# A change to a kernel

A Trainium2 kernel in raw Bass. Each change is traced through the code before it is run; then its result is given, and at the end why.

## The inputs

From the reference program:

~~~python
kernel_name = 'mk_seq_postln_d1_jaxref_r4_d61c99'
~~~

The reference program's inputs, by name, type and shape:

~~~text
L0_attn_x: float32 [8, 1024, 512]
L0_attn_wq: float32 [512, 512]
L0_attn_wk: float32 [512, 512]
L0_attn_wv: float32 [512, 512]
L0_attn_wout: float32 [512, 512]
L0_attn_lambda_q1: float32 [64]
L0_attn_lambda_q2: float32 [64]
L0_attn_lambda_k1: float32 [64]
L0_attn_lambda_k2: float32 [64]
L0_attn_subln_weight: float32 [128]
L0_ffn_gate_w: float32 [64, 512]
L0_ffn_w1: float32 [64, 352, 512]
L0_ffn_w2: float32 [64, 512, 352]
L0_ffn_w3: float32 [64, 352, 512]
L0_ffn_sw1: float32 [704, 512]
L0_ffn_sw2: float32 [512, 704]
L0_ffn_sw3: float32 [704, 512]
~~~

## The kernel

This version passes the check below. Parts that the changes do not touch are left out, as marked.

~~~python
import itertools
from contextlib import ExitStack
import numpy as np
import concourse.bass as bass
from concourse import mybir
F32 = mybir.dt.float32
F32R = mybir.dt.float32r
BF16 = mybir.dt.bfloat16
I32 = mybir.dt.int32
U32 = mybir.dt.uint32
ALU = mybir.AluOpType
ACT = mybir.ActivationFunctionType
AX = mybir.AxisListType
P = 128
BATCH, SEQ, DIM = 8, 1024, 512
TOKENS = BATCH * SEQ
KD = DIM // P
HALF = 64
SUBS = DIM // HALF
HEADS = SUBS // 2
VD = 2 * HALF
FREQ = HALF // 2
GROUP = P // FREQ
LAMBDA_INIT = 0.8 - 0.6 * float(np.exp(-0.3 * 12))
SCALE = 1.0 / (128**-0.5)
EPS = 1e-5
EXPERTS, TOPK, CAP, INTER = 64, 6, 128, 352
SHARED = 704
CHUNK = 512
DMA = 16
FULL = SHARED // P
REST = SHARED - FULL * P
UNITS = FULL + 1
GROUPS = TOKENS // CHUNK
TT = CHUNK // P
HT = -(-INTER // P)
FRONT = 2
assert REST == HALF
class Stage:
    def __init__(self, nc, name):
        self.nc, self.name, self.stack = nc, name, ExitStack()
    def __enter__(self):
        return self
    def __exit__(self, *error):
        return self.stack.__exit__(*error)
    def sbuf(self, name, shape, dt=F32):
        return self.stack.enter_context(self.nc.sbuf_tensor(f"{self.name}_{name}", shape, dt))
    def psum(self, name, shape, dt=F32):
        return self.stack.enter_context(self.nc.psum_tensor(f"{self.name}_{name}", shape, dt))
    def sem(self, name):
        return self.stack.enter_context(self.nc.semaphore(f"{self.name}_{name}"))
def split_product(nc, out, lhs, rhs, first, last):
    nc.tensor.matmul(out, lhs[0], rhs[0], start=first, stop=False)
    nc.tensor.matmul(out, lhs[0], rhs[1], start=False, stop=False)
    return nc.tensor.matmul(out, lhs[1], rhs[0], start=False, stop=last)
class SharedNet:
# ... lines 57 to 80 left out
    def load_x(self, sp, g, i, dst):
        sp.dma_start(
            dst.rearrange("p (t w) -> p t w", t=TT).bitcast(F32),
            self.x1_parts[bass.ds(g * TT, TT)].rearrange("t p w -> p t w")).then_inc(self.xt_in[i], DMA)
    def load_weights(self, sp, step):
        if step < 2:
            sp.dma_start(self.w13_raw, self.sw13_t[:, step * SHARED : (step + 1) * SHARED].rearrange("(k p) n -> p k n", p=P)).then_inc(self.shared_w13_in, DMA)
        elif step == 2:
            sp.dma_start(self.w2_raw, self.sw2_t[0 : 3 * P, :].rearrange("(k p) n -> p k n", p=P)).then_inc(self.shared_w2_in, DMA)
        else:
            sp.dma_start(self.w2_raw[:, 0:2, :], self.sw2_t[3 * P : 5 * P, :].rearrange("(k p) n -> p k n", p=P)).then_inc(self.shared_w2_in, DMA)
            for top in (0, REST):
                sp.dma_start(self.w2_raw[top : top + REST, 2, :], self.sw2_t[FULL * P : SHARED, :]).then_inc(self.shared_w2_in, DMA)
    def weights_of(self, i, step):
        if step < 2:
            return self.sw13[i][:, :, step * SHARED : (step + 1) * SHARED]
        return self.sw2[i][:, 3 * (step - 2) : 3 * (step - 2) + 3, :]
    def weights_high(self, act, step):
        if step < 2:
            act.wait_ge(self.shared_w13_in, DMA * (step + 1))
        else:
            act.wait_ge(self.shared_w2_in, DMA * (1, 4)[step - 2])
        self.nc.scalar.copy(self.weights_of(0, step), self.w13_raw if step < 2 else self.w2_raw).then_inc(self.split_hi, 1)
    def weights_low(self, dve, step):
        dve.wait_ge(self.split_hi, step + 1)
        raw = self.w13_raw if step < 2 else self.w2_raw
        self.nc.vector.tensor_tensor(self.weights_of(1, step), raw, self.weights_of(0, step).bitcast(F32), ALU.subtract).then_inc(self.split_lo, 1)
    def up(self, pe, g, u, mark, xt):
        if u >= 2 and mark != ";":
            pe.wait_ge(self.hid_done, UNITS * g + u + 1)
        parts = xt.rearrange("p (t l c w) -> p t l c w", t=TT, l=2, c=KD)
        tiles = [(0, u), (1, FULL + u)] if u < FULL else [(0, 2 * FULL)]
        for ab, tile in tiles[0:1] if mark == ":" else tiles[1:2] if mark == ";" else tiles:
            for c in range(KD):
                cols = slice(tile * P, tile * P + P)
                last = split_product(self.nc, self.ps_ab[u % 2][:, ab, :], (self.sw13[0][:, c, cols], self.sw13[1][:, c, cols]), (parts[:, :, 0, c, :], parts[:, :, 1, c, :]), c == 0, c == KD - 1)
        if mark != ":":
            last.then_inc(self.up_done, 1)
    def down(self, pe, dst, t, mark):
        toks = slice(t * P, t * P + P)
        half = FULL // 2
        for c in range(half) if mark == ":" else range(half, FULL) if mark == ";" else range(FULL):
            split_product(self.nc, dst, (self.hid_hi[:, c, toks], self.hid_lo[:, c, toks]), (self.sw2[0][:, c, :], self.sw2[1][:, c, :]), c == 0, False)
        if mark == ":":
            return
        self.nc.tensor.matmul(dst, self.hid_hi[:, FULL, toks], self.sw2[0][:, FULL, :], start=False, stop=False)
        self.nc.tensor.matmul(dst, self.hid_hi[:, FULL, toks], self.sw2[1][:, FULL, :], start=False, stop=True).then_inc(self.z_done, 1)
# ... lines 128 to 140 left out
    def act_piece(self, act, g, piece):
        if piece[0] != "z" and piece[1:] != ":":
            self.act_unit(act, g, int(piece[0]))
    def act_unit(self, act, g, u):
        n = UNITS * g + u
        w = P if u < FULL else REST
        act.wait_ge(self.up_done, n + 1 + UNITS)
        act.wait_ge(self.hid_done, n + 1)
        self.nc.scalar.activation(self.silu[u % 2][0:w, :], self.ps_ab[u % 2][0:w, 0, :], ACT.Silu).then_inc(self.silu_done, 1)
        act.wait_ge(self.hid_done, n + 3)
        if u == 0:
            act.wait_ge(self.z_done, TT * (g + 1))
        self.nc.scalar.copy(self.hid_hi[0:w, u, :], self.hid[u % 2][0:w, :]).then_inc(self.hid_hi_done, 1)
    def dve_piece(self, dve, g, piece):
        if piece[-1] == ":":
            return
        if piece[0] == "z":
            t = int(piece[1])
            self.z_copy(dve, g, t, self.ps_ab[t // 2][:, t % 2, :])
        else:
            self.dve_hid(dve, g, int(piece[0]))
            self.dve_hid_low(dve, g, int(piece[0]))
    def z_copy(self, dve, g, t, src):
        dve.wait_ge(self.z_done, TT * g + t + 1 + TT)
        dve.wait_ge(self.z_free, TT * g + t + 1)
        self.nc.vector.tensor_copy(self.z_buf[t][:], src).then_inc(self.z_read, 1)
    def dve_hid(self, dve, g, u):
        dve.wait_ge(self.silu_done, UNITS * g + u + 1)
        if u < FULL:
            self.nc.vector.tensor_tensor(self.hid[u % 2], self.ps_ab[u % 2][:, 1, :], self.silu[u % 2], ALU.mult).then_inc(self.hid_done, 1)
        else:
            self.nc.vector.tensor_tensor(self.hid[u % 2][0:REST, :], self.ps_ab[u % 2][REST:P, 0, :], self.silu[u % 2][0:REST, :], ALU.mult).then_inc(self.hid_done, 1)
    def dve_hid_low(self, dve, g, u):
        low, w = (self.hid_lo[:, u, :], P) if u < FULL else (self.hid_hi[REST:P, u, :], REST)
        dve.wait_ge(self.hid_hi_done, UNITS * g + u + 1)
        self.nc.vector.tensor_tensor(low, self.hid[u % 2][0:w, :], self.hid_hi[0:w, u, :].bitcast(F32), ALU.subtract).then_inc(self.hid_lo_done, 1)
    def add_z(self, pool, g, t):
        pool.wait_ge(self.z_read, TT * g + t + 1 + TT)
        pool.sem_inc(self.held, 1)
        self.nc.gpsimd.dma_start(self.total[bass.ds(g * CHUNK + t * P, P), :], self.z_buf[t][:], accum_op=ALU.add).then_inc(self.z_added, DMA)
def project(nc, x_t, w_qk, w_v, rope_plain, rope_cross, q_parts, k_parts, v_parts):
    x_view = x_t.rearrange("(k p) t -> p k t", p=P)
    with Stage(nc, "proj") as st:
# ... lines 184 to 217 left out
        PAIRS = 2 * SUBS // GROUP
        VT = CHUNK // P
        chunks = 2 * BATCH
        with nc.Block() as block:
# ... lines 222 to 286 left out
            def _(dve):
# ... lines 288 to 295 left out
                def qk_low(c, m):
                    dve.wait_ge(hi_done, PAIRS * c + m + 1)
                    nc.vector.tensor_tensor(out_lo[m % 2][:], turned[m % 2][:], out_hi[m % 2][:].bitcast(F32), ALU.subtract).then_inc(lo_done, 1)
                def v_low(c, m):
                    dve.wait_ge(v_hi_done, VT * c + m + 1)
                    nc.vector.tensor_tensor(v_out[m % 2][:, :, 1, :], ps_v[m % 2][:], v_out[m % 2][:, :, 0, :].bitcast(F32), ALU.subtract).then_inc(v_lo_done, 1)
                with dve.Fori(0, BATCH) as b:
                    for half in range(2):
# ... lines 304 to 306 left out
                        for m in range(PAIRS):
# ... lines 308 to 319 left out
                            dve.wait_ge(qk_read, n + 3)
                            nc.vector.tensor_tensor(turned[i][:], by_real[i][:], by_imag[i][:], ALU.add).then_inc(turned_done, 1)
                            if m:
                                qk_low(c, m - 1)
# ... lines 324 to 358 left out
def attend(nc, sh, q_parts, k_parts, v_parts, x, lambdas, subln, w_out, gate_t, ident_in, before_in, empty_slots, x1, x1_parts, total, slots, load_experts):
    TILES = SEQ // P
    QT = 4
    QUADS = 2 * HEADS
    STEPS = QUADS * QT
    DIFF, TURN, LOW, VALUE, BACK, SQUARE, OUT, GATE, ROUTE, HIT, PLACE, SLOT = 1, 2, 3, 6, 9, 10, 24, 28, 30, 31, 32, 36
    VALUE_TILES = [(0, 1, 2, 3), (4, 5, 6), (7,)]
    HALF_TILES = TILES // 2
    LOADS_QK = 8
    BIG = 1.0e6
    with Stage(nc, "att") as st:
# ... lines 370 to 405 left out
        before = st.sbuf("before", [P, P], BF16)
# ... lines 407 to 434 left out
        hit = st.sbuf("hit", [P, TOPK, EXPERTS])
        hit3 = st.sbuf("hit3", [P, TOPK // 2, EXPERTS])
        hit2 = st.sbuf("hit2", [P, EXPERTS])
        mask = st.sbuf("mask", [P, EXPERTS], BF16)
        mask_seen = st.sbuf("mask_seen", [P, EXPERTS], BF16)
        routed = st.sbuf("routed", [P, 2 * EXPERTS])
        hit_pos = st.sbuf("hit_pos", [P, TOPK, EXPERTS])
# ... lines 442 to 454 left out
        LOGITS, POS = slice(0, EXPERTS), slice(EXPERTS, 2 * EXPERTS)
# ... lines 456 to 477 left out
        route_step, chosen_done, hit_step, mask_done = (st.sem(n) for n in ("route_step", "chosen_done", "hit_step", "mask_done"))
        pos_done, routed_done, seen_done, hit_pos_done, pos_k_done = (st.sem(n) for n in ("pos_done", "routed_done", "seen_done", "hit_pos_done", "pos_k_done"))
        slot_step, slot_done, token_done, entry_free = (st.sem(n) for n in ("slot_step", "slot_done", "token_done", "entry_free"))
        scattered = [st.sem(f"scattered{i}") for i in range(QT)]
        SETUP_POOL, SETUP_DVE = 6, 8
        ROUTE_STEPS, HIT_STEPS, SLOT_STEPS, RMS_STEPS, LN_STEPS = 4, 3, 4, 4, 3
        SCATTER = DMA * TOPK
        TILES_ALL = TOKENS // P
        LOADS = {2: 0, 4: 1, 5: 2, 7: 3}
        SPLITS = {3: 0, 5: 1, 6: 2, 8: 3}
        PIECES = ["0:", "0;", "1:", "1;", "2:", "2;", "3:", "3;", "4:", "4;", "5", None, "z0", "z1", "z2", "z3"]
        FIRST_PIECE = 7
        PIECE_AT = {FIRST_PIECE + len(PIECES) * g + i: (g, piece) for g in range(FRONT) for i, piece in enumerate(PIECES) if piece}
        X_LOADS = {FIRST_PIECE + len(PIECES) * g + PIECES.index("5") + 1: g + 1 for g in range(FRONT)}
        LAST_TURNS = SLOT - QT + 1
        END = FIRST_PIECE + len(PIECES) * FRONT
        def sp_front(sp, jl):
            if jl == 2:
                sp.wait_ge(t_done, BATCH * STEPS)
                sp.wait_ge(value_done, BATCH * QUADS - 1)
                sp.wait_ge(parts_stored, DMA * (TILES_ALL - GATE // QT + 1))
                sh.load_x(sp, 0, 0, sh.x_t)
            if jl in LOADS:
# ... lines 501 to 507 left out
        def pe_front(pe, jl):
            if jl in PIECE_AT:
                sh.pe_piece(pe, *PIECE_AT[jl])
        def act_front(act, jl):
            if jl in SPLITS:
                act.wait_ge(s_done[1], BATCH * STEPS)
                act.wait_ge(value_done, BATCH * QUADS - (1 if SPLITS[jl] < 2 else 0))
                sh.weights_high(act, SPLITS[jl])
            if jl - 1 in PIECE_AT:
                sh.act_piece(act, *PIECE_AT[jl - 1])
        def dve_front(dve, jl):
            if jl in SPLITS:
                sh.weights_low(dve, SPLITS[jl])
            if jl - 1 in PIECE_AT:
                sh.dve_piece(dve, *PIECE_AT[jl - 1])
        def pool_front(pool, g):
            for t in range(TT):
                sh.add_z(pool, g, t)
            pool.wait_ge(sh.z_added, DMA * TT * (g + 1))
            pool.sem_inc(sh.z_free, TT)
        def turns(mode):
            return range(SLOT - QT + 1 if mode == "last" else STEPS)
        def live(mode, jl, lag):
            return jl >= lag if mode == "first" else jl < lag if mode == "last" else True
        def quad(b, jl, lag):
            return QUADS * b + (jl - lag) // QT, (jl - lag) // QT % QUADS
        def tile(b, jl, lag):
            at = (jl - lag) // QT
            return TILES * b + at, at % TILES, TILES // 2 * b + at // 2
        def wait_past(eng, sem, value):
            if not isinstance(value, int) or value > 0:
                eng.wait_ge(sem, value)
        def load_qk(sp, b, q):
            th, h, i = q // HEADS, q % HEADS, q % 2
            own = slice(th * CHUNK, th * CHUNK + CHUNK)
            for s in range(2):
                src = slice((2 * h + s) * FREQ, (2 * h + s + 1) * FREQ)
                for ri in range(2):
                    at = s * HALF + ri * FREQ
                    sp.dma_start(q_buf[i][at : at + FREQ].bitcast(F32), q_parts[b, :, ri, src, own].rearrange("l f t -> f l t")).then_inc(qk_in[i], DMA)
                    sp.dma_start(k_buf[i][at : at + FREQ].bitcast(F32), k_parts[b, :, ri, src, :].rearrange("l f t -> f l t")).then_inc(qk_in[i], DMA)
        def load_v(sp, b, q):
            sp.dma_start(v_buf[q % 2][:].bitcast(F32), v_parts[b, q % HEADS].rearrange("(t p) c -> p t c", p=P)).then_inc(v_in[q % 2], DMA)
# ... lines 551 to 582 left out
        def pe_turns(pe, b, mode):
            for jl in turns(mode):
# ... lines 585 to 600 left out
                if live(mode, jl, TURN):
# ... lines 602 to 604 left out
                    for c in range(TILES):
                        if c == HALF_TILES:
                            wait_past(pe, lo2_done, j)
                        last = nc.tensor.matmul(
                            ps_t[:, c, :], diff[jl % 2][:, c * P : c * P + P], ident[:], is_transpose=True,
                            start=c <= HALF_TILES, stop=c < HALF_TILES or c == TILES - 1)
                    last.then_inc(t_done, 1)
                if piece == BACK % QT and live(mode, jl, BACK):
# ... lines 613 to 618 left out
                if i < len(VALUE_TILES) and live(mode, jl, VALUE):
# ... lines 620 to 626 left out
                    for c in VALUE_TILES[i]:
                        last = split_product(
                            nc, ps_o[:], (v_buf[q % 2][:, c, 0:VD], v_buf[q % 2][:, c, VD:]),
                            (diff_hi[q % 2][:, c, :], diff_lo[q % 2][:, c, :]), c == 0, c == TILES - 1)
                    if i == len(VALUE_TILES) - 1:
                        last.then_inc(value_done, 1)
# ... lines 633 to 651 left out
        def pe_turn_heads(pe, b, jl):
            n, _, _ = tile(b, jl, OUT)
            pe.wait_ge(normed_done, n + 1)
            wait_past(pe, routed_done, n)
            for h in range(HEADS):
                last = nc.tensor.transpose(ps_m[:, h * P : h * P + P], normed[:, h, :], ident[:])
            last.then_inc(at_done, 1)
        def pe_product(pe, b, jl):
            n, _, _ = tile(b, jl, OUT)
            pe.wait_ge(weight_step, 3)
            pe.wait_ge(at_lo_done, n + 1)
            for e in range(KD):
                last = split_product(nc, ps_m[:], (heads_t[0][:, e, :], heads_t[1][:, e, :]), (wo[0][:, e, :], wo[1][:, e, :]), e == 0, e == KD - 1)
            last.then_inc(y_done, 1)
        def pe_turn_x1(pe, b, jl):
            n, k, _ = tile(b, jl, OUT)
            pe.wait_ge(sum_done, n + 1)
            pe.wait_ge(x1_done, n + 1)
            for c in range(KD):
                last = nc.tensor.transpose(ps_m[:, c * P : c * P + P], x1_buf[k % 2][:, c * P : c * P + P], ident[:])
            last.then_inc(xt_done, 1)
        def pe_gate(pe, b, jl, mode):
            n, _, _ = tile(b, jl, GATE)
            if live(mode, jl, PLACE):
                pe.wait_ge(mask_done, n)
                pe.wait_ge(seen_done, n)
                if live(mode, jl, GATE):
                    pe.wait_ge(xt_lo_done, n + 1)
                else:
                    pe.wait_ge(routed_done, n)
                nc.tensor.matmul(ps_m[:, POS], before[:], mask[:], start=True, stop=False)
                nc.tensor.matmul(ps_m[:, POS], ones[:], mask_seen[:], start=False, stop=True).then_inc(pos_done, 1)
            if live(mode, jl, GATE):
                pe.wait_ge(xt_lo_done, n + 1)
# ... lines 686 to 688 left out
        def act_turns(act, b, mode):
            for jl in turns(mode):
                piece = jl % QT
                n, k, pair = tile(b, jl, OUT)
                if piece == BACK % QT and live(mode, jl, BACK):
                    qn, _ = quad(b, jl, BACK)
# ... lines 695 to 709 left out
                if piece == 0 and live(mode, jl, GATE):
                    act.wait_ge(lmax_done, n)
                    wait_past(act, route_step, ROUTE_STEPS * (n - 1))
                    nc.scalar.activation(score_exp[:], routed[:, LOGITS], ACT.Exp, bias=logit_max[:], accum_out=score_sum[:]).then_inc(score_done, 1)
                if piece == 3 and live(mode, jl, OUT):
                    act.wait_ge(xt_done, n + 1)
# ... lines 716 to 745 left out
        def exp(act, b, jl, s):
            j, i = STEPS * b + jl, jl % 2
            act.wait_ge(max_done[s], j + 1)
            wait_past(act, diff_done, j - 1)
            if s == 0:
                q, t = jl // QT, jl % QT
                wait_past(act, normed_done, TILES * (b - 1) + QT * (q // HEADS) + t + 1)
                total = mass0[:, q // HEADS, t, q % HEADS : q % HEADS + 1]
            else:
                total = mass1[:, i : i + 1]
            nc.scalar.activation(prob[s][i][:], ps_s[s][:], ACT.Exp, bias=neg_max[:, s, i : i + 1], accum_out=total).then_inc(exp_done[s], 1)
        def dve_turns(dve, b, mode):
            for jl in turns(mode):
                piece = jl % QT
                n, k, pair = tile(b, jl, OUT)
                if live(mode, jl, LOW):
                    _, q = quad(b, jl, LOW)
# ... lines 763 to 765 left out
                    nc.vector.tensor_tensor(diff_lo[q % 2][own], ps_t[:, 0:HALF_TILES, :], diff_hi[q % 2][own].bitcast(F32), ALU.subtract).then_inc(lo_done, 1)
                if piece == 1 and live(mode, jl, OUT):
                    dve.wait_ge(at_hi_done, n + 1)
                    nc.vector.tensor_tensor(heads_t[1][:], ps_m[:].rearrange("p (h t) -> p h t", t=P), heads_t[0][:].bitcast(F32), ALU.subtract).then_inc(at_lo_done, 1)
                if live(mode, jl, DIFF):
                    i = (jl - DIFF) % 2
                    j = STEPS * b + jl - DIFF
                    q1, t1 = (jl - DIFF) // QT % QUADS, (jl - DIFF) % QT
                    dve.wait_ge(exp_done[1], j + 1)
                    nc.vector.reciprocal(mass1_inv[:, i : i + 1], mass1[:, i : i + 1]).then_inc(inv_done, 1)
                if live(mode, jl, 0):
                    row_max(dve, b, jl, 0)
                    row_max(dve, b, jl, 1)
                if piece == 2 and live(mode, jl, OUT):
                    dve.wait_ge(sum_done, n + 1)
                    nc.vector.bn_stats(stats[:], summed[:]).then_inc(stats_done, 1)
                if piece == 2 and live(mode, jl, ROUTE):
                    dve_route(dve, b, jl, 0)
                if piece == 2 and live(mode, jl, OUT):
                    dve.wait_ge(stats_done, n + 1)
                    wait_past(dve, ln_done, n)
                    dve.sem_inc(held, 1)
                    nc.vector.bn_aggr(mean_var[:], stats[:]).then_inc(mv_done, 1)
                if piece == 2 and live(mode, jl, ROUTE):
                    dve_route(dve, b, jl, 1)
                if piece == 3 and live(mode, jl, HIT):
                    dve_hit(dve, b, jl)
                if piece == 0 and live(mode, jl, SLOT):
                    r = tile(b, jl, SLOT)[0]
                    dve.wait_ge(hit_pos_done, r + 2)
                    nc.vector.tensor_reduce(pos_k[:], hit_pos[:], AX.X, ALU.add).then_inc(pos_k_done, 1)
                if piece == 0 and live(mode, jl, GATE):
                    read_routed(dve, n - 1, live(mode, jl, PLACE))
                    dve.wait_ge(routed_done, n)
                    nc.vector.tensor_reduce(logit_max[:], routed[:, LOGITS], AX.X, ALU.max, negate=True).then_inc(lmax_done, 1)
                elif piece == 0 and live(mode, jl, PLACE):
                    read_last_positions(dve)
                if live(mode, jl, DIFF):
                    dve.wait_ge(inv_done, j + 1)
                    nc.vector.scalar_tensor_tensor(weight2[:, i : i + 1], mass1_inv[:, i : i + 1], mass0[:, q1 // HEADS, t1, q1 % HEADS : q1 % HEADS + 1], neg_lam[:], ALU.mult, ALU.mult).then_inc(weight_done, 1)
                if live(mode, jl, DIFF):
                    dve.wait_ge(weight_done, j + 1)
                    wait_past(dve, t_done, j - 1)
                    nc.vector.scalar_tensor_tensor(diff[i][:], prob[1][i][:], weight2[:, i : i + 1], prob[0][i][:], ALU.mult, ALU.add).then_inc(diff_done, 1)
                if piece == 1 and live(mode, jl, OUT):
                    dve.wait_ge(y_done, n + 1)
                    dve.wait_ge(x_loaded[k % 2], DMA * (pair + 1))
                    wait_past(dve, x1_done, n)
                    nc.vector.tensor_tensor(summed[:], ps_m[:], x_in[k % 2][:], ALU.add).then_inc(sum_done, 1)
                if piece == 3 and live(mode, jl, OUT):
                    dve.wait_ge(xt_hi_done, n + 1)
                    nc.vector.tensor_tensor(x1_t[:, 1], ps_m[:].rearrange("p (h t) -> p h t", t=P), x1_t[:, 0].bitcast(F32), ALU.subtract).then_inc(xt_lo_done, 1)
                if mode == "last":
                    dve_front(dve, jl)
        def dve_route(dve, b, jl, place):
            r, k, _ = tile(b, jl, ROUTE)
            done = ROUTE_STEPS * r
            if place == 0:
                dve.wait_ge(score_done, r + 1)
                nc.vector.reciprocal(score_inv[:], score_sum[:]).then_inc(route_step, 1)
                wait_past(dve, chosen_done, r)
                dve.sem_inc(held, 1)
                nc.vector.max(top_val[:], score_exp[:]).then_inc(route_step, 1)
            if place == 1:
                dve.wait_ge(route_step, done + 2)
                dve.sem_inc(held, 1)
                nc.vector.max_index(top_idx[:], top_val[:], score_exp[:]).then_inc(route_step, 1)
                dve.wait_ge(entry_free, r + 1)
                nc.vector.tensor_scalar(entry[k % QT][:, :, 1], top_val[:, 0:TOPK], score_inv[:], None, ALU.mult).then_inc(route_step, 1)
        def dve_hit(dve, b, jl):
            r, _, _ = tile(b, jl, HIT)
            dve.wait_ge(route_step, ROUTE_STEPS * r + 3)
            dve.wait_ge(hit_pos_done, r + 1)
            nc.vector.tensor_tensor(
                hit[:], iota[:].unsqueeze(1).to_broadcast([P, TOPK, EXPERTS]),
                top_idx[:, 0:TOPK].unsqueeze(2).to_broadcast([P, TOPK, EXPERTS]), ALU.is_equal).then_inc(hit_step, 1)
        def read_routed(dve, n, placed):
            dve.wait_ge(gate_done, n + 1)
            wait_past(dve, score_done, n)
            if placed:
                dve.wait_ge(pos_done, n)
                nc.vector.tensor_copy(routed[:], ps_m[:, 0 : 2 * EXPERTS]).then_inc(routed_done, 1)
                see_mask(dve)
            else:
                nc.vector.tensor_copy(routed[:, LOGITS], ps_m[:, LOGITS]).then_inc(routed_done, 1)
        def read_last_positions(dve):
            dve.wait_ge(pos_done, TILES_ALL)
            nc.vector.tensor_copy(routed[:, POS], ps_m[:, POS]).then_inc(routed_done, 1)
            see_mask(dve)
        def see_mask(dve):
            nc.vector.tensor_tensor(mask_seen[:], mask_seen[:], mask[:], ALU.add).then_inc(seen_done, 1)
        def row_max(dve, b, jl, s):
            i = jl % 2
            dve.wait_ge(s_done[s], STEPS * b + jl + 1)
            nc.vector.tensor_reduce(neg_max[:, s, i : i + 1], ps_s[s][:], AX.X, ALU.max, negate=True).then_inc(max_done[s], 1)
        def pool_norm(pool, n, par, t, j):
            pool.wait_ge(exp_done[0], j + 1)
            nc.gpsimd.tensor_tensor(mass_squared[:], mass0[:, par, t, :], mass0[:, par, t, :], ALU.mult).then_inc(rms_step, 1)
            pool.wait_ge(rms_step, RMS_STEPS * n + 1)
            nc.gpsimd.tensor_tensor(eps_mass[:], mass_squared[:], eps_col[:], ALU.mult).then_inc(rms_step, 1)
            pool.wait_ge(rms_step, RMS_STEPS * n + 2)
            pool.wait_ge(square_done, j + 1)
            nc.gpsimd.tensor_tensor(rms_sum[:], squares[:, par, t, :], eps_mass[:], ALU.add).then_inc(rms_step, 1)
            pool.wait_ge(rms_step, RMS_STEPS * n + 3)
            nc.gpsimd.tensor_tensor(rms[:], rms_sum[:], pow_col[:], ALU.pow).then_inc(rms_step, 1)
            pool.wait_ge(rms_step, RMS_STEPS * n + 4)
            wait_past(pool, at_done, n)
            nc.gpsimd.tensor_tensor(normed[:], raw[:, par, t, :, :], rms[:].unsqueeze(2).to_broadcast([P, HEADS, VD]), ALU.mult).then_inc(normed_done, 1)
        def pool_tiles(pool, b, final):
            for k in range(TILES):
                n = TILES * b + k
                early = n if isinstance(b, int) else TILES
                pool.wait_ge(mv_done, n + 1)
                wait_past(pool, x1_done, n)
                nc.gpsimd.tensor_tensor(var_eps[:], mean_var[:, 1:2], eps_col[:, 0:1], ALU.add).then_inc(ln_step, 1)
                nc.gpsimd.tensor_tensor(neg_mean[:], zeros[:, 0:1], mean_var[:, 0:1], ALU.subtract).then_inc(ln_step, 1)
                pool.wait_ge(ln_step, LN_STEPS * n + 2)
                nc.gpsimd.tensor_tensor(rstd[:], var_eps[:], pow_col[:, 0:1], ALU.pow).then_inc(ln_step, 1)
                pool.wait_ge(ln_step, LN_STEPS * n + 3)
                nc.gpsimd.tensor_tensor(shift[:], neg_mean[:], rstd[:], ALU.mult).then_inc(ln_done, 1)
                if early >= QT:
                    pool.wait_ge(scattered[k % QT], SCATTER * (2 * b + (k - QT) // QT + 1))
                    pool.sem_inc(entry_free, 1)
                if k < TILES - 1:
                    par, t = (k + 1) // QT, (k + 1) % QT
                    pool_norm(pool, n + 1, par, t, STEPS * b + QT * HEADS * par + QT * (HEADS - 1) + t)
                elif not final:
                    pool_norm(pool, n + 1, 0, 0, STEPS * (b + 1) + QT * (HEADS - 1))
                if early >= 1:
                    pool_choose(pool, n - 1, (k - 1) % 2)
                if early >= 2:
                    pool_scatter(pool, n - 2, k - 2)
                if early >= 1:
                    pool_hit_pos(pool, n - 1)
        def pool_hit_pos(pool, n):
            pool.wait_ge(routed_done, n + 2)
            pool.wait_ge(hit_step, HIT_STEPS * (n + 1))
            pool.wait_ge(pos_k_done, n + 1)
            nc.gpsimd.tensor_tensor(hit_pos[:], hit[:], routed[:, POS].unsqueeze(1).to_broadcast([P, TOPK, EXPERTS]), ALU.mult).then_inc(hit_pos_done, 1)
        def pool_choose(pool, n, par):
            pool.wait_ge(route_step, ROUTE_STEPS * n + 3)
            pool.sem_inc(held, 1)
            nc.gpsimd.tensor_copy(chosen[par][:], top_idx[:, 0:TOPK]).then_inc(chosen_done, 1)
            pool.wait_ge(hit_step, HIT_STEPS * n + 1)
            nc.gpsimd.tensor_tensor(hit3[:], hit[:, 0 : TOPK // 2, :], hit[:, TOPK // 2 :, :], ALU.add).then_inc(hit_step, 1)
            pool.wait_ge(hit_step, HIT_STEPS * n + 2)
            nc.gpsimd.tensor_tensor(hit2[:], hit3[:, 0, :], hit3[:, 1, :], ALU.add).then_inc(hit_step, 1)
            pool.wait_ge(hit_step, HIT_STEPS * n + 3)
            pool.wait_ge(seen_done, n + 1)
            nc.gpsimd.tensor_tensor(mask[:], hit2[:], hit3[:, 2, :], ALU.add).then_inc(mask_done, 1)
        def pool_scatter(pool, n, at):
            par, four = at % 2, at % QT
            done = SLOT_STEPS * n
            pool.wait_ge(chosen_done, n + 1)
            pool.wait_ge(pos_k_done, n + 2)
            pool.sem_inc(held, 1)
            nc.gpsimd.tensor_scalar(over[:], pos_k[:], float(CAP), BIG, ALU.is_ge, ALU.mult).then_inc(slot_step, 1)
            nc.gpsimd.tensor_scalar(first_slot[:], chosen[par][:], float(CAP), None, ALU.mult).then_inc(slot_step, 1)
            nc.gpsimd.tensor_copy(entry[four][:, :, 0], token[:].to_broadcast([P, TOPK])).then_inc(token_done, 1)
            pool.wait_ge(slot_step, done + 2)
            nc.gpsimd.tensor_tensor(slot_f[:], first_slot[:], pos_k[:], ALU.add).then_inc(slot_step, 1)
            pool.wait_ge(token_done, 2 * n + 1)
            pool.sem_inc(held, 1)
            nc.gpsimd.tensor_scalar(token[:], token[:], float(P), None, ALU.add).then_inc(token_done, 1)
            pool.wait_ge(slot_step, done + 3)
            nc.gpsimd.tensor_tensor(slot_sum[:], slot_f[:], over[:], ALU.add).then_inc(slot_step, 1)
            pool.wait_ge(slot_step, done + 4)
            pool.sem_inc(held, 1)
            nc.gpsimd.tensor_copy(slot[four][:], slot_sum[:]).then_inc(slot_done, 1)
            pool.wait_ge(route_step, ROUTE_STEPS * (n + 1))
            pool.wait_ge(token_done, 2 * n + 2)
            pool.wait_ge(slot_done, n + 1)
            pool.sem_inc(held, 1)
            for c in range(TOPK):
                nc.gpsimd.indirect_dma_start(
                    slots, bass.IndirectOffsetOnAxis(ap=slot[four][:, c : c + 1], axis=0), entry[four][:, c, :], None,
                    bounds_check=EXPERTS * CAP - 1, oob_is_err=False,
                ).then_inc(scattered[four], DMA)
        with nc.Block() as block:
            @block.sync
            def _(sp):
# ... lines 947 to 966 left out
                sp.wait_ge(pads_out, 3 * DMA)
                sp.wait_ge(parts_stored, DMA * TILES_ALL)
                for i in range(2):
                    sp.wait_ge(x1_stored[i], 2 * DMA * (TILES_ALL // 2))
                for i in range(QT):
                    sp.wait_ge(scattered[i], SCATTER * (TILES_ALL // QT))
            @block.tensor
            def _(pe):
                pe.sem_inc(sh.up_done, UNITS)
                pe.sem_inc(sh.z_done, TT)
                pe.wait_ge(consts_in, 2 * DMA)
                pe.wait_ge(before_done, 2)
                pe.wait_ge(setup_dve, SETUP_DVE)
                pe_turns(pe, 0, "first")
                with pe.Fori(1, BATCH) as b:
                    pe_turns(pe, b, "steady")
                pe_turns(pe, BATCH, "last")
                for jl in range(LAST_TURNS, END + 1):
                    pe_front(pe, jl)
            @block.scalar
            def _(act):
                act.wait_ge(setup_dve, 2)
                nc.scalar.activation(lam_exp[:], lam_sum[:], ACT.Exp).then_inc(setup_act, 1)
                act_turns(act, 0, "first")
                with act.Fori(1, BATCH) as b:
                    act_turns(act, b, "steady")
                act_turns(act, BATCH, "last")
                for jl in range(LAST_TURNS, END + 1):
                    act_front(act, jl)
            @block.vector
            def _(dve):
                dve.sem_inc(seen_done, 1)
                dve.sem_inc(sh.hid_done, 2)
                dve.sem_inc(sh.z_read, TT)
                dve.wait_ge(consts_in, 2 * DMA)
                nc.vector.tensor_scalar(neg_ident[:], ident[:], -1.0, None, ALU.mult).then_inc(before_done, 1)
                nc.vector.tensor_copy(before[:], before_f[:]).then_inc(before_done, 1)
                dve.wait_ge(lam_loaded, DMA)
                nc.vector.tensor_tensor(lam_prod[:], lam_in[:, 0:2, :], lam_in[:, 2:4, :], ALU.mult).then_inc(setup_dve, 1)
                dve.wait_ge(setup_dve, 1)
                nc.vector.tensor_reduce(lam_sum[:], lam_prod[:], AX.X, ALU.add).then_inc(setup_dve, 1)
                nc.vector.memset(ones[:], 1.0).then_inc(setup_dve, 1)
                nc.vector.memset(mask_seen[:], 0.0).then_inc(setup_dve, 1)
# ... lines 1010 to 1022 left out
                    dve_front(dve, jl)
            @block.gpsimd
            def _(pool):
                pool.sem_inc(entry_free, QT)
                pool.sem_inc(sh.z_free, TT)
                nc.gpsimd.memset(zeros[:], 0.0).then_inc(setup_pool, 1)
                nc.gpsimd.memset(pow_col[:], -0.5).then_inc(setup_pool, 1)
                nc.gpsimd.memset(eps_col[:], EPS).then_inc(setup_pool, 1)
                nc.gpsimd.iota(iota_i[:], [[1, EXPERTS]], base=0, channel_multiplier=0).then_inc(setup_pool, 1)
                nc.gpsimd.iota(token_i[:], [[0, 1]], base=0, channel_multiplier=1).then_inc(setup_pool, 1)
                nc.gpsimd.memset(square_junk[:], 0.0).then_inc(setup_pool, 1)
                nc.gpsimd.memset(hit_pos[:], 0.0).then_inc(hit_pos_done, 1)
                pool.wait_ge(setup_pool, SETUP_POOL)
                pool.wait_ge(pads_out, 3 * DMA)
                pool.wait_ge(weights_in, 3 * DMA)
                pool.wait_ge(setup_dve, SETUP_DVE)
                nc.gpsimd.tensor_tensor(wo_raw[:], wo_raw[:], subln_col[:].unsqueeze(2).to_broadcast([P, KD, DIM]), ALU.mult).then_inc(weight_step, 1)
                pool.wait_ge(setup_act, 3)
                nc.gpsimd.tensor_tensor(wo[1][:], wo_raw[:], wo[0][:].bitcast(F32), ALU.subtract).then_inc(weight_step, 1)
                nc.gpsimd.tensor_tensor(gate[1][:], gate_raw[:], gate[0][:].bitcast(F32), ALU.subtract).then_inc(weight_step, 1)
                pool_norm(pool, 0, 0, 0, QT * (HEADS - 1))
                pool_tiles(pool, 0, False)
                with pool.Fori(1, BATCH - 1) as b:
                    pool_tiles(pool, b, False)
                pool_tiles(pool, BATCH - 1, True)
                pool_choose(pool, TILES_ALL - 1, (TILES_ALL - 1) % 2)
                pool_scatter(pool, TILES_ALL - 2, TILES_ALL - 2)
                pool_hit_pos(pool, TILES_ALL - 1)
                for i in range(2):
                    pool.wait_ge(x1_stored[i], 2 * DMA * (TILES_ALL // 2))
                pool_scatter(pool, TILES_ALL - 1, TILES_ALL - 1)
                for g in range(FRONT):
                    pool_front(pool, g)
def load_first(sp, sh, w13_t, e):
    sp.dma_start(sh.w13_raw, w13_t[e].rearrange("(k p) n -> p k n", p=P)).then_inc(sh.w13_in, DMA)
def load_second(sp, sh, w2_t, e):
    last = INTER - (HT - 1) * P
    sp.dma_start(sh.w2_raw[:, 0 : HT - 1, :], w2_t[e, 0 : (HT - 1) * P, :].rearrange("(k p) n -> p k n", p=P)).then_inc(sh.w2_in, DMA)
    sp.dma_start(sh.w2_raw[0:last, HT - 1, :], w2_t[e, (HT - 1) * P : INTER, :]).then_inc(sh.w2_in, DMA)
def experts(nc, sh, x1, slots, w13_t, w2_t, ident_in, total, out):
    SIX, FOUR, MIXED = 6, 4, 10
    PURE = list(range(FRONT + MIXED + 1, GROUPS))
    LAST = INTER - (HT - 1) * P
    FIN = 3
    assert SIX * MIXED + FOUR == EXPERTS
    with Stage(nc, "exp") as st:
        W13, W2, XT, ROWS = 2 * KD * INTER, HT * DIM, 2 * KD * CHUNK, TT * DIM
        loaded, w13_raw, w2_raw = sh.loaded, sh.w13_raw, sh.w2_raw
        split = st.sbuf("split", [P, 2 * (W13 + W2)], F32R)
        w13 = [split[:, i * W13 : (i + 1) * W13].rearrange("p (k n) -> p k n", k=KD) for i in range(2)]
        w2 = [split[:, 2 * W13 + i * W2 : 2 * W13 + (i + 1) * W2].rearrange("p (k n) -> p k n", k=HT) for i in range(2)]
        x_t = [sh.x_t, split[:, 0:XT]]
        fin = [split[:, XT + i * ROWS : XT + (i + 1) * ROWS].bitcast(F32) for i in range(2)] + [st.sbuf("fin", [P, ROWS])[:]]
        fin = [rows.rearrange("p (t d) -> p t d", t=TT) for rows in fin]
        done = [loaded[:, i * ROWS : (i + 1) * ROWS].rearrange("p (t d) -> p t d", t=TT) for i in range(2)]
# ... lines 1078 to 1122 left out
        FINISH = {g: list(range(5 * q, 5 * q + 5)) for q, g in enumerate(PURE)}
        def of_g(g):
            return (SIX * g - SIX * FRONT, SIX // 2 * g - SIX // 2 * FRONT)
        def load_w13(sp, e):
            load_first(sp, sh, w13_t, e)
        def load_w2(sp, e):
            load_second(sp, sh, w2_t, e)
        def w13_high(act, e):
            act.wait_ge(w13_in, DMA * (e + 1))
            nc.scalar.copy(w13[0], w13_raw).then_inc(w13_hi_done, 1)
        def w2_high(act, e):
            act.wait_ge(w2_in, 2 * DMA * (e + 1))
            nc.scalar.copy(w2[0][:, 0 : HT - 1, :], w2_raw[:, 0 : HT - 1, :])
            nc.scalar.copy(w2[0][0:LAST, HT - 1, :], w2_raw[0:LAST, HT - 1, :]).then_inc(w2_hi_done, 1)
        def w13_low(dve, e):
            dve.wait_ge(w13_hi_done, e + 1)
            nc.vector.tensor_tensor(w13[1], w13_raw, w13[0].bitcast(F32), ALU.subtract).then_inc(w13_lo_done, 1)
        def w2_low(dve, e):
            dve.wait_ge(w2_hi_done, e + 1)
            full, rest = (slice(0, P), slice(0, HT - 1)), (slice(0, LAST), HT - 1)
            nc.vector.tensor_tensor(w2[1][full], w2_raw[full], w2[0][full].bitcast(F32), ALU.subtract)
            nc.vector.tensor_tensor(w2[1][rest], w2_raw[rest], w2[0][rest].bitcast(F32), ALU.subtract).then_inc(w2_lo_done, 1)
        def sp_group(sp, g, plan, final):
            for r in range(len(plan)):
                e = of_g(g)[0] + r
                if r == len(plan) - 1:
                    sp.wait_ge(up_done, UNITS * (g + 2))
                    sp.sem_inc(held, 1)
                    sh.load_x(sp, g + 1, 0, x_t[0])
                if not (final and r == len(plan) - 1):
                    sp.wait_ge(w2_lo_done, e + 1)
                    load_w2(sp, e + 1)
                if not (final and r >= len(plan) - 2):
                    sp.wait_ge(w13_lo_done, e + 2)
                    load_w13(sp, e + 2)
        def sp_pure(sp, g):
            q = g - PURE[0]
            if q == 0:
                sp.wait_ge(ey_done, EXPERTS + 1)
            if g + 1 < GROUPS:
                sp.wait_ge(up_done, UNITS * (g + 1))
                sh.load_x(sp, g + 1, (q + 1) % 2, x_t[(q + 1) % 2])
            if q == 0:
                sp.wait_ge(added, DMA * EXPERTS)
            for f in FINISH[g]:
                load_rows(sp, f)
        def load_rows(sp, f):
            if f >= FIN:
                sp.wait_ge(fin_normed, f - FIN + 1)
            sp.wait_ge(z_added, DMA * TT * (f + 1))
            sp.dma_start(fin[f % FIN], total[f * CHUNK : (f + 1) * CHUNK, :].rearrange("(p t) d -> p t d", t=TT)).then_inc(fin_in[f % FIN], DMA)
# ... lines 1174 to 1207 left out
        def pe_pure(pe, g):
            q = g - PURE[0]
            pe.wait_ge(xt_in[q % 2], DMA * (q // 2 + 1 if q % 2 else PURE[0] + q // 2 + 1))
            for u in range(UNITS):
                if q == 0 and u < 2:
                    pe.wait_ge(z_read, TT * (g + 1))
                elif u < 2:
                    pe.wait_ge(hid_done, UNITS * g + u + 1)
                sh.up(pe, g, u, "", x_t[q % 2])
                if u == 0 and q:
                    pe_down(pe, g - 1)
        def pe_down(pe, g):
            pe.wait_ge(hid_lo_done, UNITS * (g + 1))
            if g == PURE[0]:
                pe.wait_ge(ye_done, EXPERTS + 1)
            for t in range(TT):
                if g > PURE[0]:
                    pe.wait_ge(z_read, TT * g + t + 1)
                sh.down(pe, z_banks[t][:], t, "")
        def act_group(act, g, plan, final):
            for r in range(len(plan)):
                e, i = of_g(g)[0] + r, r % 2
# ... lines 1230 to 1248 left out
        def act_pure(act, g):
            q = g - PURE[0]
            for u in range(UNITS):
                sh.act_unit(act, g, u)
                if u == 0 and q:
                    act_finish(act, FINISH[g - 1][4])
                if u >= 2:
                    act_finish(act, FINISH[g][u - 2])
        def act_finish(act, f):
            i = f % FIN
            act.wait_ge(fin_ready, f + 1)
            if f >= 2:
                act.wait_ge(fin_out[f % 2], DMA * (f // 2))
            for t in range(TT):
                last = nc.scalar.activation(done[f % 2][:, t, :], fin[i][:, t, :], ACT.Identity, bias=shift[i][:, t : t + 1], scale=rstd[i][:, t : t + 1])
            last.then_inc(fin_normed, 1)
            act.wait_ge(fin_normed, f + 1)
            act.dma_start(out[f * CHUNK : (f + 1) * CHUNK, :].rearrange("(p t) d -> p t d", t=TT), done[f % 2]).then_inc(fin_out[f % 2], DMA)
        def dve_group(dve, g, plan, final):
            for r in range(len(plan)):
                e, i = of_g(g)[0] + r, r % 2
# ... lines 1270 to 1274 left out
                dve.wait_ge(eht_done, e + 1)
                nc.vector.tensor_tensor(e_hid[:], ps_b[:, 0:INTER], e_silu[:], ALU.mult).then_inc(ehid_done, 1)
                sh.dve_piece(dve, g, plan[r][1])
                dve.wait_ge(eht_hi_done, e + 1)
# ... lines 1279 to 1283 left out
        def dve_pure(dve, g):
            q = g - PURE[0]
            for u in range(UNITS):
                sh.dve_hid(dve, g, u)
                if u == 0 and q:
                    dve_down(dve, g - 1)
                sh.dve_hid_low(dve, g, u)
                if u:
                    dve_finish(dve, FINISH[g][u - 1])
        def dve_down(dve, g):
            for t in range(TT):
                sh.z_copy(dve, g, t, z_banks[t][:])
        def dve_finish(dve, f):
            i = f % FIN
            dve.wait_ge(fin_in[i], DMA * (f // FIN + 1))
            for t in range(TT):
                last = nc.vector.bn_stats(fin_stats[i][:, t, :], fin[i][:, t, :])
            last.then_inc(fin_stats_done, 1)
            dve.wait_ge(fin_stats_done, f + 1)
            if f >= FIN:
                dve.wait_ge(fin_ready, f - FIN + 1)
            for t in range(TT):
                last = nc.vector.bn_aggr(mean_var[i][:, t, :], fin_stats[i][:, t, :])
            last.then_inc(fin_mv_done, 1)
        def pick(pool, e, r):
            i = r % 2
            nc.gpsimd.tensor_copy(rows[r][:], row_of[:, bass.ds(e, 1)]).then_inc(row_picked, 1)
            nc.gpsimd.tensor_copy(gates[i][:], gate_of[:, bass.ds(e, 1)]).then_inc(gate_picked, 1)
            pool.wait_ge(row_picked, e + 1)
            pool.wait_ge(xet_done, e)
            pool.sem_inc(held, 1)
            nc.gpsimd.indirect_dma_start(
                xe[i][:], None, x1, bass.IndirectOffsetOnAxis(ap=rows[r][:, 0:1], axis=0),
                bounds_check=TOKENS + CAP - 1, oob_is_err=False,
            ).then_inc(gathered[i], DMA)
        def z_tiles(pieces):
            return [int(p[1]) for p in pieces if p[0] == "z" and p[-1] != ":"]
        def pool_after(pool, g, r, plan):
            pool.wait_ge(added, DMA * (of_g(g)[0] + r + 1))
            pool.sem_inc(ye_free, 1)
            for t in z_tiles(plan[r]):
                sh.add_z(pool, g, t)
        def pool_z_free(pool, g, r, plan):
            tiles = z_tiles(plan[r])
            if tiles:
                pool.wait_ge(z_added, DMA * (TT * g + tiles[-1] + 1))
                pool.sem_inc(z_free, len(tiles))
        def pool_group(pool, g, plan, first, final):
            for r in range(len(plan)):
                e, i = of_g(g)[0] + r, r % 2
# ... lines 1334 to 1348 left out
        def pool_pure(pool, g):
            if g > PURE[0]:
                pool_down(pool, g - 1)
            for f in FINISH[g]:
                pool_finish(pool, f)
        def pool_down(pool, g):
            for t in range(TT):
                sh.add_z(pool, g, t)
                pool.wait_ge(z_added, DMA * (TT * g + t + 1))
                pool.sem_inc(z_free, 1)
        def pool_finish(pool, f):
            i = f % FIN
            pool.wait_ge(fin_mv_done, f + 1)
            if f >= FIN:
                pool.wait_ge(fin_normed, f - FIN + 1)
            nc.gpsimd.tensor_tensor(var_eps[i][:], mean_var[i][:, :, 1], eps_col[:], ALU.add).then_inc(fin_step, 1)
            nc.gpsimd.tensor_tensor(neg_mean[i][:], zeros[:], mean_var[i][:, :, 0], ALU.subtract).then_inc(fin_step, 1)
            pool.wait_ge(fin_step, 3 * f + 2)
            nc.gpsimd.tensor_tensor(rstd[i][:], var_eps[i][:], pow_col[:], ALU.pow).then_inc(fin_step, 1)
            pool.wait_ge(fin_step, 3 * f + 3)
            nc.gpsimd.tensor_tensor(shift[i][:], neg_mean[i][:], rstd[i][:], ALU.mult).then_inc(fin_ready, 1)
        with nc.Block() as block:
            @block.sync
# ... lines 1372 to 1402 left out
            def _(act):
                act.sem_inc(ye_done, 1)
                w13_high(act, 0)
                with act.Fori(FRONT, FRONT + MIXED) as g:
                    act_group(act, g, PLAN6, False)
                act_group(act, FRONT + MIXED, PLAN4, True)
                for g in PURE:
                    act_pure(act, g)
                act_finish(act, FINISH[PURE[-1]][4])
                act_finish(act, GROUPS - 1)
# ... lines 1413 to 1450 left out
def layer(nc, x, x_t, w_qk, w_v, w_out, lambdas, subln, gate_t, w13_t, w2_t, sw13_t, sw2_t, rope, ident, before, empty_slots, out):
    q_parts = nc.dram_tensor("q_parts", (BATCH, 2, 2, SUBS * FREQ, SEQ), F32).ap()
    k_parts = nc.dram_tensor("k_parts", (BATCH, 2, 2, SUBS * FREQ, SEQ), F32).ap()
    v_parts = nc.dram_tensor("v_parts", (BATCH, HEADS, SEQ, 2 * VD), F32).ap()
    x1 = nc.dram_tensor("x1", (TOKENS + CAP, DIM), F32).ap()
    x1_parts = nc.dram_tensor("x1_parts", (TOKENS // P, P, 2 * DIM), F32).ap()
    total = nc.dram_tensor("total", (TOKENS + CAP, DIM), F32).ap()
    slots = nc.dram_tensor("slots", (EXPERTS * CAP, 2), F32).ap()
    project(nc, x_t, w_qk, w_v, (rope[0], rope[2]), (rope[1], rope[3]), q_parts, k_parts, v_parts)
    def load_experts(sp):
        load_first(sp, sh, w13_t, 0)
        load_second(sp, sh, w2_t, 0)
# ... lines 1463 to 1466 left out
def shape_constants():
    inv = 1.0 / 10000.0 ** (np.arange(0, HALF, 2)[: HALF // 2].astype(np.float64) / HALF)
    angle = np.outer(np.arange(SEQ), inv)
    cos = np.tile(np.cos(angle).astype(np.float32).T, (GROUP, 1))
    sin = np.tile(np.sin(angle).astype(np.float32).T, (GROUP, 1))
    plain, cross = np.stack([cos, sin], 1), np.stack([-sin, cos], 1)
    rope = np.stack([plain * np.float32(SCALE), cross * np.float32(SCALE), plain, cross])
    ident = np.eye(P, dtype=np.float32)
    before = np.triu(np.ones((P, P), np.float32), 1)
    empty = np.zeros((EXPERTS * CAP, 2), np.float32)
    empty[:, 0] = TOKENS + np.tile(np.arange(CAP), EXPERTS)
    return {"rope": np.ascontiguousarray(rope), "ident": ident, "before": before, "empty_slots": empty}
def by_rotation(w):
    w = w.reshape(SUBS // GROUP, GROUP, FREQ, 2, DIM)
    return w.transpose(0, 3, 1, 2, 4).reshape(DIM, DIM).T
def kernel(**inputs):
# ... lines 1483 to 1505 left out
    for name, value in arrays.items():
        arrays[name] = value = np.ascontiguousarray(value)
        args[name] = nc.dram_tensor(f"in_{name}", value.shape, mybir.dt.from_np(value.dtype), kind="ExternalInput").ap()
    out = nc.dram_tensor("out", (TOKENS, DIM), F32, kind="ExternalOutput").ap()
# ... lines 1510 to 1513 left out
~~~

## The check

Each version is built for the chip and then run in the instruction-level simulator with its race detector on. The run must end, and the outputs must be finite and agree with the reference within bounds. A version can fail by a data race, a semaphore race, a deadlock, NaN or inf, wrong values, a read of memory that it has not written, or a refusal by the build. The simulator fills memory that was never written with NaN and refuses most reads of bytes that still belong to an earlier tile.

## Change 1, to the kernel above

~~~diff
--- before.py
+++ after.py
@@ -790,9 +790,15 @@
                     dve_route(dve, b, jl, 1)
                 if piece == 3 and live(mode, jl, HIT):
                     dve_hit(dve, b, jl)
+                    if mode == "last":
+                        dve_mask(dve, tile(b, jl, HIT)[0])
+                if mode == "last" and piece == 1 and live(mode, jl, PLACE + 1) and tile(b, jl, PLACE + 1)[0] >= FIRST_LATE:
+                    dve_hit_pos(dve, tile(b, jl, PLACE + 1)[0])
                 if piece == 0 and live(mode, jl, SLOT):
                     r = tile(b, jl, SLOT)[0]
                     dve.wait_ge(hit_pos_done, r + 2)
+                    if mode == "last" and r >= FIRST_LATE:
+                        dve.wait_ge(slot_step, SLOT_STEPS * (r - 1) + 3)
                     nc.vector.tensor_reduce(pos_k[:], hit_pos[:], AX.X, ALU.add).then_inc(pos_k_done, 1)
                 if piece == 0 and live(mode, jl, GATE):
                     read_routed(dve, n - 1, live(mode, jl, PLACE))
@@ -895,8 +901,22 @@
                     pool_choose(pool, n - 1, (k - 1) % 2)
                 if early >= 2:
                     pool_scatter(pool, n - 2, k - 2)
-                if early >= 1:
+                if early >= 1 and not (final and n - 1 >= FIRST_LATE):
                     pool_hit_pos(pool, n - 1)
+        FIRST_LATE = TILES_ALL - TILES + 1
+        def dve_mask(dve, n):
+            dve.wait_ge(hit_step, HIT_STEPS * n + 1)
+            nc.vector.tensor_tensor(hit3[:], hit[:, 0 : TOPK // 2, :], hit[:, TOPK // 2 :, :], ALU.add).then_inc(hit_step, 1)
+            dve.wait_ge(hit_step, HIT_STEPS * n + 2)
+            nc.vector.tensor_tensor(hit2[:], hit3[:, 0, :], hit3[:, 1, :], ALU.add).then_inc(hit_step, 1)
+            dve.wait_ge(hit_step, HIT_STEPS * n + 3)
+            dve.wait_ge(seen_done, n + 1)
+            nc.vector.tensor_tensor(mask[:], hit2[:], hit3[:, 2, :], ALU.add).then_inc(mask_done, 1)
+        def dve_hit_pos(dve, n):
+            dve.wait_ge(routed_done, n + 2)
+            dve.wait_ge(hit_step, HIT_STEPS * (n + 1))
+            dve.wait_ge(pos_k_done, n + 1)
+            nc.vector.tensor_tensor(hit_pos[:], hit[:], routed[:, POS].unsqueeze(1).to_broadcast([P, TOPK, EXPERTS]), ALU.mult).then_inc(hit_pos_done, 1)
         def pool_hit_pos(pool, n):
             pool.wait_ge(routed_done, n + 2)
             pool.wait_ge(hit_step, HIT_STEPS * (n + 1))
@@ -906,6 +926,8 @@
             pool.wait_ge(route_step, ROUTE_STEPS * n + 3)
             pool.sem_inc(held, 1)
             nc.gpsimd.tensor_copy(chosen[par][:], top_idx[:, 0:TOPK]).then_inc(chosen_done, 1)
+            if isinstance(n, int) and n >= FIRST_LATE:
+                return
             pool.wait_ge(hit_step, HIT_STEPS * n + 1)
             nc.gpsimd.tensor_tensor(hit3[:], hit[:, 0 : TOPK // 2, :], hit[:, TOPK // 2 :, :], ALU.add).then_inc(hit_step, 1)
             pool.wait_ge(hit_step, HIT_STEPS * n + 2)
@@ -1047,7 +1069,6 @@
                 pool_tiles(pool, BATCH - 1, True)
                 pool_choose(pool, TILES_ALL - 1, (TILES_ALL - 1) % 2)
                 pool_scatter(pool, TILES_ALL - 2, TILES_ALL - 2)
-                pool_hit_pos(pool, TILES_ALL - 1)
                 for i in range(2):
                     pool.wait_ge(x1_stored[i], 2 * DMA * (TILES_ALL // 2))
                 pool_scatter(pool, TILES_ALL - 1, TILES_ALL - 1)
~~~

### Trace

1. The diff, in order.
 - Hunk 1 (`dve_turns`): in "last" mode, `dve_mask` follows `dve_hit`; `dve_hit_pos` runs at piece 1 with lag PLACE+1; the `pos_k` reduce gains a `slot_step` wait. Buffers: `hit`, `hit3`, `hit2`, `mask`, `hit_pos`, `routed`, `pos_k`. Semaphores: `hit_step`, `mask_done`, `hit_pos_done`, `slot_step`.
 - Hunk 2: `pool_tiles` skips `pool_hit_pos` in the final batch for n-1 >= FIRST_LATE; FIRST_LATE, `dve_mask` and `dve_hit_pos` are defined.
 - Hunk 3: `pool_choose` returns after the `chosen` copy for integer n >= FIRST_LATE.
 - Hunk 4: the trailing `pool_hit_pos(pool, TILES_ALL - 1)` goes.

2. Does each tile get each job once? TILES = 8, QT = 4, TILES_ALL = 64, so FIRST_LATE = 57. In "last" mode b = 8 and jl runs 0..32.
 - HIT = 31, piece 3, jl < 31: jl = 3 gives (3-31)//4 = -7, tile 57; jl = 15 gives tile 60; jl = 27 gives tile 63. Masks 57..63 are on Vector.
 - PLACE+1 = 33, piece 1: jl = 1 gives tile 56, rejected by `>= FIRST_LATE`; jl = 5 gives 57; jl = 29 gives 63.
 - Pool: `pool_tiles(pool, BATCH - 1, True)` has n = 56..63. At n = 57 it does choose(56) in full and hit_pos(56). From n = 58 both moved parts are skipped, and so is the trailing one.
 Seven masks and seven products move, and seven go away. In the Fori n is not an int there, and `final` is False, so nothing changes.

3. What does `pos_k_done` count? SLOT = 36 starts in steady b = 1, jl = 0: (0-36)//4 = -9, so r = -1, reducing the memset `hit_pos` under `hit_pos_done >= 1`. Reduce r therefore leaves `pos_k_done` = r+2, and the wait n+1 in `dve_hit_pos` means reduce n-1, not reduce n. No self-cycle exists.

4. Vector order for tile 57 by hand.
 - jl 0: reduce 55; read_routed(57) (n from OUT is 58, minus 1); see_mask makes `seen_done` 58.
 - jl 3: dve_hit(57) waits `hit_pos_done >= 58`, which is Pool's hit_pos(56). `hit_step` goes to 172; `dve_mask` waits 172, 173, 174 and `seen_done >= 58`, all already issued before it on this engine.
 - jl 4: reduce 56, then read_routed(58), `routed_done` 59.
 - jl 5: dve_hit_pos(57) waits `routed_done` 59, `hit_step` 174, `pos_k_done` 58. All precede it.
 - jl 7: dve_hit(58) waits `hit_pos_done` 59.
 - jl 8: reduce 57 waits `hit_pos_done` 59 and `slot_step` 4*56+3 = 227.
 At the end: jl 28 does reduce 62 and `read_last_positions` (`routed_done` 65); jl 29 does hit_pos(63), needing 65 and `pos_k_done` 64; jl 32 does reduce 63. Every self-wait looks backwards.

5. The Trainium skill's Vector page says that the DRAIN does not make a same-engine read-after-write safe. Is every new pair on Vector covered by a wait?
 - hit to hit3 to hit2 to mask: `hit_step` +1, +2, +3. The mask reads `hit3[:, 2, :]` also, finished before hit2 began.
 - hit_pos to reduce: `hit_pos_done`, r+2.
 - mask(57) to see_mask in read_routed(58): no direct `mask_done` wait is on Vector. But `dve.wait_ge(pos_done, n)` with n = 58 needs the PE product of tile 57, and `pe.wait_ge(mask_done, n)` precedes that product. The chain orders it. `read_last_positions` waits `pos_done` 64 likewise.
 - routed to hit_pos: `routed_done` n+2.

6. Write-after-read on the same buffers.
 - `routed` POS: hit_pos(57) reads it; the next write is read_routed(59) at jl 8, after the reduce's `hit_pos_done >= 59` earlier in that turn. The last one, at jl 28, follows reduce 62.
 - `mask`: PE's read of mask(56) is done by `pos_done >= 57` in read_routed(57), and see_mask by `seen_done`.
 - `hit`: held by `hit_pos_done`, and by `hit_step` for the hit3 read.
 - `hit_pos`: rewritten only after `pos_k_done`.

7. Handover from Pool at tile 56: can Vector's hit3(57) meet Pool's mask(56) still reading hit3 or hit2? read_routed(57) at jl 0 waited `pos_done` 57, PE waited `mask_done` 57 for that product, so mask(56) was finished. hit_pos(56) itself waited `hit_step` 171. Ordered.

8. Semaphores with two incrementing engines. `hit_step`: Pool ends at 171 before Vector's 172 through hit_pos(56). `mask_done`: 57 by Pool precedes 58 by Vector, by step 7. `hit_pos_done`: Pool's 58 is waited by Vector before it adds 59. `slot_step` is incremented by Pool alone; 227 needs the slot_f increment, since slot_f waits done+2 first. No wait can be met by a wrong increment.

9. `pos_k` rewriting. Formerly Pool's hit_pos(r) sat behind scatter(r-1) in Pool's program. That link is cut from 57 on. Both readers, `over` and `slot_f`, are complete at `SLOT_STEPS * (r - 1) + 3`, since slot_f waits done+2, which covers `over`. For r = 56 the old link remains, hit_pos(56) following scatter(55) with its `slot_done` wait. Closed by the added wait.

10. Does that wait make a cycle? Reduce r sits at jl R = 8+4(r-57). Scatter(r-1) is in Pool iteration r+1. For r = 57: iteration 58 needs `mv_done` 59 (bn_aggr at jl 2), choose(57) needs `route_step` 231 (jl 2), scatter(56) needs `pos_k_done` 58 (jl 4). pool_norm(59) needs `at_done` 59, whose transposes wait `normed_done` 59 and `routed_done` 58, both earlier. bn_aggr(59) at jl 6 needs `ln_done` 59, and route(58) `chosen_done` 58, both before scatter(56) in Pool. At the end, reduce 63 at jl 32 needs scatter(62), which needs choose(63) (jl 26) and reduce 62 (jl 28). Scatter(63) waits `pos_k_done` 65 after that. The bodies of `pe_turns` and `act_turns` are partly left out; the printed waits show no backward edge.

11. Did the waits dropped from Pool order anything else? `over`, `first_slot`, `slot_f` and `slot_sum` are rewritten after `slot_step` and `slot_done` waits; `chosen[par]` alternates and its reader is waited by `slot_step`; `rms` is covered by `mv_done`; `rstd` and `shift` by `x1_done`; `slot` and `entry` by `scattered`. `top_idx` is protected by `chosen_done`, still incremented before the early return, while Vector's own hit read completes under the new `hit_step` waits.

12. Legality: `hit*`, `routed` and `hit_pos` are F32 and `mask` BF16, all in SBUF on 128 partitions, so both inputs start in one quadrant. Vector already writes BF16 `mask_seen` and uses such broadcasts in `dve_hit`. The values are 0/1 sums and small products, the same on either engine. Port sharing with Pool costs only time. FIRST_LATE is bound before the Block bodies run the closures.

13. Weighing: the riskiest new access is the Vector rewrite of `pos_k` while Pool may still read it, closed by `dve.wait_ge(slot_step, SLOT_STEPS * (r - 1) + 3)`. Next is see_mask reading Vector's own mask, closed through `pos_done`. The residue is in unseen PE and ACT lines. The forecast is that the version passes.

Verdict before the run: it passes the check (chance of passing: 90 in 100).

### Result

The version passed the check. It also gave the right result on a Trainium2 chip.

## Why change 1 passed

A near version failed with a data race:

~~~text
RaceCondition: Single-core race (core 0)
WRITE(att_pos_k) without proper synchronization with prior op READ(att_pos_k) which is Pool instruction #1679, but this WRITE is only synchronized with Pool instructions through #1675.
Prior Instruction I-10396 :  PL TensorTensor wait:S[att_slot_step]>=246 out=[dt.float32@att_slot_f_set:[[6, 128], [1, 6]]] in=[dt.float32@att_first_slot_set:[[6, 128], [1, 6]], dt.float32@att_pos_k_set:[[6, 128], [1, 6]]] op=AluOpType.add  update:S[att_slot_step]++1
[cut]
~~~

From that version to this one:

~~~diff
--- before.py
+++ after.py
@@ -798,4 +798,6 @@
                     r = tile(b, jl, SLOT)[0]
                     dve.wait_ge(hit_pos_done, r + 2)
+                    if mode == "last" and r >= FIRST_LATE:
+                        dve.wait_ge(slot_step, SLOT_STEPS * (r - 1) + 3)
                     nc.vector.tensor_reduce(pos_k[:], hit_pos[:], AX.X, ALU.add).then_inc(pos_k_done, 1)
                 if piece == 0 and live(mode, jl, GATE):
~~~

The easiest place to break was Vector's rewrite of `pos_k`. In the earlier kernel Pool issued `pool_hit_pos(pool, r)` after `pool_scatter` of tile r-1. The reduce's `dve.wait_ge(hit_pos_done, r + 2)` therefore also covered Pool's reads of `pos_k`. For tiles 57 to 63 the product is now Vector's own, so that wait no longer says anything about that scatter.

Two Pool instructions read `pos_k`: `over` and `slot_f`. Since `slot_f` first waits `slot_step` done + 2, the count `SLOT_STEPS * (r - 1) + 3` means both have finished. The added wait demands exactly that.

The near version lacked only this wait and the `if` above it. Its message names the `slot_f` add, waiting `slot_step` >= 246 = 4*61 + 2, so the reader is scatter(61). The cut message does not print the writer's instruction; likely it is reduce 62, which here waits 4*61 + 3 = 247. There the write was synchronized with Pool only through #1675, short of #1679.

The deciding rule, from the message, is that a write must be ordered after another engine's prior read of those bytes. The wait closes no cycle on the printed lines: scatter(r-1) needs reduce r-1, never reduce r. The moved mask chain keeps its own `hit_step` waits.

The trace in hindsight. The forecast was right. Step 9 decided it: it saw that the link through Pool's program order is cut from tile 57 on and that the added wait replaces it. The near version's message confirms that this was the live risk. Step 10 rested partly on the left-out bodies of `pe_turns` and `act_turns`; the passing run settles that no deadlock arises there. The builder's acceptance of the Vector operands in step 12 is settled too.

To carry over. When a producer moves from one engine to another, list the reads that its old queue position ordered before its semaphore, and check that the overwriter of those bytes now waits on the last reader's own count or is ordered after that reader by a chain of other waits.
